# A change to a kernel

A Trainium2 kernel in raw Bass. Each change is traced through the code before it is run; then its result is given, and at the end why.

## The inputs

From the reference program:

~~~python
kernel_name = 'mk_gnn_resnorm_d1_gnn_r64_7cd2ed'
_drawn_inputs = setup_inputs
def setup_inputs(seed: int=0):
    np.random.seed(seed)
    _w = jnp.asarray
    def _rec_inputs():
        import jax
        import jax.numpy as jnp
        _gk = jax.random.key(seed)
        x = -0.0001006 + 1 * jax.random.normal(jax.random.fold_in(_gk, 1), (100000, 96), jnp.float32)
        src = jax.random.randint(jax.random.fold_in(_gk, 2), (25000,), 0, 100000, jnp.int32)
        dst = jnp.minimum((100000 * jax.random.uniform(jax.random.fold_in(_gk, 3), (25000,)) ** 2.0).astype(jnp.int32), 99999)
        _o = jnp.argsort(dst, stable=True)
        src = src[_o]
        dst = dst[_o]
        edge_attr_32 = 0.000196303 + 1.00016 * jax.random.normal(jax.random.fold_in(_gk, 11), (25000, 32), jnp.float32)
        return (x, src, dst, edge_attr_32)
    x, src, dst, edge_attr_32 = _rec_inputs()
    def _L0_gnn_setup():
        import jax, jax.numpy as jnp
        import numpy as np
        N, E = (50000, 12500)
        DIN = DOUT = 96
        DE = 32
        def _egnn_conv(x, src, dst, edge_attr, W_msg, W_edge, W_root, b):
            msg = x[src] @ W_msg + edge_attr @ W_edge
            agg = jax.ops.segment_max(msg, dst, num_segments=x.shape[0])
            agg = jnp.where(jnp.isneginf(agg), 0.0, agg)
            return agg + x @ W_root + b
        key = jax.random.key(seed)
        ks = jax.random.split(key, 10)
        rn = lambda k, sh, sc: jax.random.normal(k, sh, jnp.float32) * sc
        return {'X': rn(ks[0], (N, DIN), 1.0), 'edge_index': jax.random.randint(ks[1], (2, E), 0, N, jnp.int32), 'edge_attr': rn(ks[2], (E, DE), 1.0), 'W1_msg': rn(ks[3], (DIN, DOUT), DIN ** (-0.5)), 'W1_edge': rn(ks[4], (DE, DOUT), DE ** (-0.5)), 'W1_root': rn(ks[5], (DIN, DOUT), DIN ** (-0.5)), 'b1': jnp.zeros((DOUT,), jnp.float32), 'W2_msg': rn(ks[6], (DOUT, DOUT), DOUT ** (-0.5)), 'W2_edge': rn(ks[7], (DE, DOUT), DE ** (-0.5)), 'W2_root': rn(ks[8], (DOUT, DOUT), DOUT ** (-0.5)), 'b2': jnp.zeros((DOUT,), jnp.float32)}
    _L0_gnn_all = _L0_gnn_setup()
    _L0_gnn_in = {k: v for k, v in _L0_gnn_all.items() if k in ('W1_msg', 'W1_edge', 'W1_root', 'b1', 'W2_msg', 'W2_edge', 'W2_root', 'b2')}
    del _L0_gnn_all
    return {'x': x, 'src': src, 'dst': dst, 'edge_attr_32': edge_attr_32, 'L0_gnn_W1_msg': _L0_gnn_in['W1_msg'], 'L0_gnn_W1_edge': _L0_gnn_in['W1_edge'], 'L0_gnn_W1_root': _L0_gnn_in['W1_root'], 'L0_gnn_b1': _L0_gnn_in['b1'], 'L0_gnn_W2_msg': _L0_gnn_in['W2_msg'], 'L0_gnn_W2_edge': _L0_gnn_in['W2_edge'], 'L0_gnn_W2_root': _L0_gnn_in['W2_root'], 'L0_gnn_b2': _L0_gnn_in['b2']}
def setup_inputs(seed=0):
    import zlib
    import numpy as np
    out = dict(_drawn_inputs(seed))
    spreads = {'L0_gnn_b1': (0.0, 0.1), 'L0_gnn_b2': (0.0, 0.1)}
    factors = {}
    for name, (base, spread) in spreads.items():
        noise = np.random.default_rng([zlib.crc32(name.encode()), seed]).standard_normal(out[name].shape)
        drawn = base * np.exp(spread * noise) if base else spread * noise
        out[name] = jnp.asarray(drawn.astype(out[name].dtype))
    for name, factor in factors.items():
        out[name] = (out[name] * factor).astype(out[name].dtype)
    return out
~~~

## The kernel

This version passes the check below. Parts that the changes do not touch are left out, as marked.

~~~python
from contextlib import ExitStack
import concourse.bass as bass
from concourse import mybir
N, E, D, DE = 100000, 25000, 96, 32
P = 128
Q = 4
GE = P * Q
G = -(-E // GE)
EP = G * GE
R = 8
CN = P * R
C = -(-(N + 1) // CN)
NP = C * CN
HR = R // 2
HN = CN // 2
BK = EP // P
FLT_MAX = 3.4028234663852886e38
SLOPE = 0.01
EPS = 1e-5
assert C == 2 * G and G % 2 == 1 and HN == GE and EP > E
ALU = mybir.AluOpType
ACT = mybir.ActivationFunctionType
# ... lines 23 to 35 stand in the diff
        def sb(name, shape, dt=F32):
            return ctx.enter_context(nc.sbuf_tensor(name, shape, dt))
        def sem(name):
            return ctx.enter_context(nc.semaphore(name))
# ... lines 40 to 43 left out
        root_src = nc.dram_tensor("root_src", [G, D, GE], F32).ap()
        h1_dst = nc.dram_tensor("h1_dst", [G, D, GE], F32).ap()
        wm = [sb("wm1", [P, D]), sb("wm2", [P, D])]
        wr1 = sb("wr1", [D, D])
        wr2 = sb("wr2", [D + 1, D])
        b1c = sb("b1c", [D, 1])
        ident = sb("ident", [P, P])
# ... lines 51 to 76 left out
        C2 = sb("C2", [P, 2, HR, D])
        Y = sb("Y", [P, 2, R, D])
# ... lines 79 to 85 stand in the diff
        XDT = sb("XDT", [D, 2, GE])
        SB = sb("SB", [P, 2, GE], I32)
        GEQ = sb("GEQ", [P, 2, GE])
        RUN = sb("RUN", [D, 2, GE])
        SC = sb("SC", [D, 2, GE])
        RT = sb("RT", [D, 2, GE])
        HD = sb("HD", [D + 1, 2, GE])
        ROW = sb("ROW", [P, 2, Q, D])
        CE = sb("CE", [P, 2, Q, D])
        YE = sb("YE", [P, G * Q, D])
        STE = sb("STE", [P, Q, 6])
        MVE = sb("MVE", [P, 2, Q, 2])
        SDE = sb("SDE", [P, 2, Q])
        RSE = sb("RSE", [P, Q])
# ... lines 100 to 103 left out
        p_src, p_dst, p_msg, p_row, p_look = ps("p_src"), ps("p_dst"), ps("p_msg"), ps("p_row"), ps("p_look")
        def turned(t):
            return t.rearrange("m (q p) -> m p q", q=Q)
        def in_order(t):
            return t.rearrange("m (p q) -> m p q", q=Q)
        def rows4(t):
            return t[:, 0:Q * D].rearrange("p (q f) -> p q f", q=Q)
# ... lines 111 to 114 left out
        ea_in = sem2("ea_in")
        run_in = sem2("run_in")
        srcs_in = sem2("srcs_in")
        root_in = sem2("root_in")
        hd_in = sem2("hd_in")
        xg_in = sem2("xg_in")
        xd_in = sem2("xd_in")
        runs_out = sem("runs_out")
        zero_out = sem("zero_out")
        row_out = sem2("row_out")
        root_out = sem2("root_out")
        hd_out = sem2("hd_out")
# ... lines 127 to 134 left out
        look_set = sem("look_set")
# ... lines 136 to 145 left out
        c2_leaky = sem("c2_leaky")
        y_sum = sem("y_sum")
# ... lines 148 to 153 stand in the diff
        dst_turned = sem("dst_turned")
        xs_ready = sem("xs_ready")
        xdt_ready = sem("xdt_ready")
        msg_mm = sem("msg_mm")
        root_mm = sem("root_mm")
        rootd_mm = sem("rootd_mm")
        root_act = sem("root_act")
        geq_ready = sem("geq_ready")
# ... lines 162 to 164 left out
        scanned = sem("scanned")
        hd_sum = sem("hd_sum")
        hd_ready = sem("hd_ready")
        row_turned = sem("row_turned")
        row_ready = sem("row_ready")
        agg_sum = sem("agg_sum")
        c2e_mm = sem("c2e_mm")
        c2e_act = sem("c2e_act")
        c2e_leaky = sem("c2e_leaky")
        ye_sum = sem("ye_sum")
        stats_e = sem("stats_e")
        mean_var_e = sem("mean_var_e")
        std_e = sem("std_e")
# ... lines 178 to 190 stand in the diff
            sp.dma_start(dsti[:], dst_q).then_inc(index_in, 16)
            sp.dma_start(dstn[:], dst_next_q).then_inc(index_in, 16)
# ... lines 193 to 195 left out
            sp.dma_start(wm[0][0:D, :], w1_msg).then_inc(weights_in, 16)
            sp.dma_start(wm[0][D:P, :], w1_edge).then_inc(weights_in, 16)
            sp.dma_start(wm[1][0:D, :], w2_msg).then_inc(weights_in, 16)
            sp.dma_start(wm[1][D:P, :], w2_edge).then_inc(weights_in, 16)
            sp.dma_start(wr1[:], w1_root).then_inc(weights_in, 16)
            sp.dma_start(wr2[0:D, :], w2_root).then_inc(weights_in, 16)
            sp.dma_start(wr2[D:D + 1, :], b2).then_inc(weights_in, 16)
            sp.dma_start(b1c[:], b1).then_inc(weights_in, 16)
# ... lines 204 to 208 left out
            def load_dense(c):
                if c.past(1):
                    sp.wait_ge(x_turned, c.n * 2 - 2)
                sp.dma_start(XT[:, c.par, :], xcols[:, bass.ds(c.n * CN, CN)]).then_inc(xt_in[c.par], 16)
            def load_edges(s, g):
                if s.past(1):
                    sp.wait_ge(msg_mm, s.n - 1)
                sp.dma_start(XS[D:P, s.par, :], ea_t[:, bass.ds(g.n * GE, GE)]).then_inc(ea_in[s.par], 16)
                if s.past(1):
                    sp.wait_ge(scanned, s.n - 1)
                sp.dma_start(RUN[:, s.par, :], same_run[bass.ds(g.n * GE, GE)].partition_broadcast(D))\
                  .then_inc(run_in[s.par], 16)
            def store_dense(c):
                sp.wait_ge(y_ready, c.n + 1)
                sp.dma_start(out[bass.ds(c.n * CN, CN), :].rearrange("(p r) f -> p (r f)", p=P),
                             Y[:, c.par, :, :].rearrange("p r f -> p (r f)")).then_inc(y_out[c.par], 16)
            def store_a(g):
                sp.wait_ge(xd_in[g.par], (g.turn + 1) * 16 * Q)
                sp.dma_start(YE[:, bass.ds(g.n * Q, Q), :].rearrange("p q f -> p (q f)"),
                             XD[:, g.par, :, :].rearrange("p q f -> p (q f)")).then_inc(xd_kept[g.par], 16)
                sp.wait_ge(root_act, g.n + 1)
                sp.dma_start(root_src[bass.ds(g.n, 1), :, :].rearrange("g d e -> d (g e)"),
                             RT[:, g.par, :]).then_inc(root_out[g.par], 16)
                sp.wait_ge(hd_ready, g.n + 1)
                sp.dma_start(h1_dst[bass.ds(g.n, 1), :, :].rearrange("g d e -> d (g e)"),
                             HD[0:D, g.par, :]).then_inc(hd_out[g.par], 16)
# ... lines 235 to 262 stand in the diff
                sp.dma_start(RT[:, g.par, :], root_src[bass.ds(g.n, 1), :, :].rearrange("g d e -> d (g e)"))\
                  .then_inc(root_in[g.par], 16)
                if g.past(1):
# ... lines 266 to 283 stand in the diff
        def _(pool):
            tick_pool = pool.alloc_register("tick_pool")
# ... lines 286 to 288 left out
            pool.memset(ident[:], 0.0).then_inc(ident_set, 1)
            pool.wait_ge(ident_set, 2)
            pool.affine_select(out=ident[:], in_=ident[:], compare_op=ALU.not_equal, fill=1.0, base=0,
                               pattern=[[-1, P]], channel_multiplier=1).then_inc(ident_set, 1)
            pool.wait_ge(index_in, 48)
            def gather(to, rows, idx, par, bound, done):
                for q in range(Q):
                    pool.indirect_dma_start(
# ... lines 297 to 304 stand in the diff
                pool.tensor_copy(idx_s[:, g.par, :], srci[:, bass.ds(g.n * Q, Q)]).then_inc(idx_copied, 1)
                pool.tensor_copy(idx_d[:, g.par, :], dsti[:, bass.ds(g.n * Q, Q)]).then_inc(idx_copied, 1)
                if g.past(1):
                    pool.wait_ge(src_turned, g.n - 1)
                pool.wait_ge(idx_copied, g.n * 2 + 2)
                pool.reg_add(tick_pool, tick_pool, 1)
                gather(XG, xrows, idx_s, g.par, NP - 1, xg_in)
                if g.past(1):
                    pool.wait_ge(xd_kept[g.par], g.turn * 16)
# ... lines 314 to 338 stand in the diff
                pool.wait_ge(idx_copied, g.n + 3 * G + 1)
                pool.wait_ge(staged[g.par], (g.turn + 1) * 16)
                pool.reg_add(tick_pool, tick_pool, 1)
                for q in range(Q):
                    pool.indirect_dma_start(
# ... lines 344 to 350 stand in the diff
        def _(pe):
            pe.wait_ge(weights_in, 128)
            pe.wait_ge(ident_set, 3)
            def h1_half(c, h):
                if h == 0:
                    pe.wait_ge(xt_in[c.par], (c.turn + 1) * 16)
                if c.past(0) or h:
# ... lines 358 to 370 stand in the diff
                for r in range(HR):
                    last = pe.matmul(p_c2[:, r * D:(r + 1) * D], H1[:, h, r * P:(r + 1) * P], wr2[:],
                                     start=True, stop=True)
                last.then_inc(c2_mm, 1)
            def look_up(g, j):
                if g.past(0) or j:
                    pe.wait_ge(le_counted, g.n * 2 + j)
                    pe.wait_ge(sg_counted, g.n * 2 + j)
                for i in range(2):
                    q = 2 * j + i
                    last = pe.matmul(p_look[:, i * (BK + 1):(i + 1) * (BK + 1)], GEQ[:, g.par, q::Q], steps[:],
                                     start=True, stop=True)
                last.then_inc(looked, 1)
            def turn_group(src, par, to, done):
# ... lines 385 to 449 stand in the diff
            act.wait_ge(ident_set, 3)
            act.wait_ge(src_set, 1)
            def h1_half(c, h):
                act.wait_ge(h1_mm, c.n * 2 + h + 1)
                if c.past(0):
                    act.wait_ge(c2_mm, c.n * 2 + h - 1)
                act.activation(H1[0:D, h, :], p_h1[0:D, :], ACT.Identity, bias=b1c[:]).then_inc(h1_act, 1)
            def c2_half(c, h):
                act.wait_ge(c2_mm, c.n * 2 + h + 1)
                if c.past(0):
                    act.wait_ge(y_sum, c.n * 2 + h - 1)
                act.activation(C2[:, h, :, :], rows4(p_c2), ACT.Copy, scale=SLOPE).then_inc(c2_act, 1)
            def std_of(c):
                act.wait_ge(mean_var, c.n + 1)
                if c.past(1):
                    act.wait_ge(rstd, c.n - 1)
                act.activation(SD[:, c.par, :], MV[:, c.par, :, 1], ACT.Sqrt, bias=epsc[:]).then_inc(std, 1)
            def signs(g, j):
                act.wait_ge(looked, g.n * 2 + j + 1)
                for i in range(2):
                    t = g.n * Q + 2 * j + i
# ... lines 471 to 525 stand in the diff
            dve.reg_mov(tick_dve, 0)
            chained = [0]
# ... lines 528 to 533 left out
            chain(dve.tensor_scalar(runs[:], runs[:], 2.0, -1.0, ALU.mult, ALU.add))
            dve.tensor_scalar(runs[:], runs[:], FLT_MAX, None, ALU.mult).then_inc(runs_set, 1)
# ... lines 536 to 548 left out
            def leaky(t):
                return dve.scalar_tensor_tensor(out=t, in0=t, scalar=SLOPE, in1=t, op0=ALU.mult, op1=ALU.max)
            def h1_half(c, h):
                dve.wait_ge(h1_act, c.n * 2 + h + 1)
                leaky(H1[0:D, h, :]).then_inc(h1_leaky, 1)
            def c2_half(c, h):
                dve.wait_ge(c2_act, c.n * 2 + h + 1)
                dve.tensor_tensor(C2[:, h, :, :], rows4(p_c2), C2[:, h, :, :], ALU.max).then_inc(c2_leaky, 1)
            def y_half(c, h):
                dve.wait_ge(c2_leaky, c.n * 2 + h + 1)
                dve.wait_ge(x_turned, c.n * 2 + h + 1)
                if h == 0 and c.past(1):
                    dve.wait_ge(y_out[c.par], c.turn * 16)
                dve.tensor_tensor(Y[:, c.par, h * HR:(h + 1) * HR, :], rows4(p_x), C2[:, h, :, :], ALU.add)\
                   .then_inc(y_sum, 1)
            def stats_of(c):
# ... lines 565 to 568 left out
                for r in range(R):
                    last = dve.bn_stats(ST[:, r, :], Y[:, c.par, r, :])
                last.then_inc(stats, 1)
                dve.wait_ge(stats, c.n + 1)
                dve.reg_add(tick_dve, tick_dve, 1)
# ... lines 574 to 587 stand in the diff
                for i in range(2):
                    t = g.n * Q + 2 * j + i
                    at = i * (BK + 1)
                    dve.tensor_scalar(junk_v[:, i, :], p_look[:, at:at + BK], srcf[:, bass.ds(t, 1)], 0.0, ALU.is_le,
                                      ALU.add, accum_out=n_le[:, bass.ds(t, 1)])
                    last = dve.tensor_copy(n_bk[:, bass.ds(t, 1)], p_look[:, at + BK:at + BK + 1])
                last.then_inc(le_counted, 1)
            def scan(s, first):
                dve.wait_ge(msg_mm, s.n + 1)
                dve.wait_ge(run_in[s.par], (s.turn + 1) * 16)
                start = -FLT_MAX if first else SC[:, 1 - s.par, GE - 1:GE]
                if s.past(0):
# ... lines 600 to 638 stand in the diff
            chain(dve.scalar_tensor_tensor(out=found[:], in0=n_le[:], scalar=2.0, in1=n_sg[:], op0=ALU.mult, op1=ALU.add))
            chain(dve.tensor_scalar(found[:], found[:], float(BK), None, ALU.is_gt))
            chain(dve.tensor_tensor(last[:], n_le[:], n_bk[:], ALU.add))
            chain(dve.tensor_scalar(last[:], last[:], float(-1 - EP), None, ALU.add))
            chain(dve.tensor_tensor(last[:], last[:], found[:], ALU.mult))
            dve.tensor_scalar(aggi[:], last[:], float(EP), None, ALU.add).then_inc(aggi_set, 1)
            for par, turns in ((0, G // 2 + 1), (1, G // 2)):
                dve.wait_ge(xd_kept[par], 16 * turns)
            dve.wait_ge(root_mm, G)
            dve.wait_ge(row_turned, G)
# ... lines 649 to 654 stand in the diff
                for q in range(Q):
                    y = YE[:, bass.ds(g.n * Q + q, 1), :]
                    last = dve.tensor_scalar(y, y, MVE[:, g.par, q, 0:1], RSE[:, q:q + 1], ALU.subtract, ALU.mult)
                last.then_inc(ye_ready, 1)
            def leaky_e(g):
                dve.wait_ge(c2e_act, g.n + 1)
                dve.tensor_tensor(CE[:, g.par, :, :], rows4(p_row), CE[:, g.par, :, :], ALU.max)\
                   .then_inc(c2e_leaky, 1)
            def sum_e(g):
                dve.wait_ge(c2e_leaky, g.n + 1)
                dve.tensor_tensor(ye(g), ye(g), CE[:, g.par, :, :], ALU.add).then_inc(ye_sum, 1)
                if g.past(0):
                    dve.wait_ge(mean_var_e, g.n)
                dve.wait_ge(ye_sum, g.n + 1)
                dve.reg_add(tick_dve, tick_dve, 1)
                for q in range(Q):
                    last = dve.bn_stats(STE[:, q, :], YE[:, bass.ds(g.n * Q + q, 1), :])
                last.then_inc(stats_e, 1)
                dve.wait_ge(stats_e, g.n + 1)
                dve.reg_add(tick_dve, tick_dve, 1)
# ... lines 675 to 712 stand in the diff
    import concourse.bacc as bacc
# ... lines 714 to 725 left out
    before = np.concatenate([np.full(1, -1, dst.dtype), dst_p[:EP - 1]])
# ... lines 727 to 749 left out
~~~

## The check

Each version is built for the chip and then run in the instruction-level simulator with its race detector on. The run must end, and the outputs must be finite and agree with the reference within bounds. A version can fail by a data race, a semaphore race, a deadlock, NaN or inf, wrong values, a read of memory that it has not written, or a refusal by the build. The simulator fills memory that was never written with NaN and refuses most reads of bytes that still belong to an earlier tile. The race detector takes semaphore waits and drains, with what follows from them, as order. Queue order serves between TensorE's matmuls and transposes, except in the row-tile case below; on another engine it does not order a compute instruction's write after an earlier compute instruction's read, whatever the distance. It also counts as data races, when nothing orders them, two engines on one PSUM bank and 32-partition quadrant, reads included; two matmuls from different row tiles of one tiling mode into one bank and quadrant; and two Pool instructions in which different Q7 cores both read or both write the same 16 partitions, the cores being counted from each operand's start partition. A wait on an engine's compute instruction covers its earlier compute instructions. Most reads of SBUF or PSUM bytes last written under another tensor's name are refused, padding included.

## Change 1, to the kernel above

~~~diff
--- before.py
+++ after.py
@@ -23,13 +23,18 @@
 F32 = mybir.dt.float32
 I32 = mybir.dt.int32
 class Step:
-    def __init__(self, k, o):
+    def __init__(self, k, o, k0=None):
+        self.k, self.o, self.k0 = k, o, k if k0 is None else k0
         self.n = k * 2 + o
         self.par = o % 2
         self.turn = k + o // 2
-        self.least = o + 2 * (k if isinstance(k, int) else 1)
+        self.looped = k0 is not None
+    def shift(self, d):
+        return Step(self.k, self.o + d, self.k0 if self.looped else None)
     def past(self, d):
-        return self.least > d
+        return 2 * self.k0 + self.o > d
+    def within(self, count):
+        return self.looped or 0 <= self.n < count
 def build(nc, xrows, xcols, ea_t, src_q, dst_q, dst_next_q, src_flat, dst_b, dst_prev_b, dst_shift_b,
           w1_msg, w1_edge, w1_root, b1, w2_msg, w2_edge, w2_root, b2, out):
     with ExitStack() as ctx:
@@ -79,7 +84,8 @@
         ST = sb("ST", [P, R, 6])
         MV = sb("MV", [P, 2, R, 2])
         SD = sb("SD", [P, 2, R])
-        RS = sb("RS", [P, R])
+        RS = sb("RS", [P, 2, R])
+        NM = sb("NM", [P, 2, R])
         XG = sb("XG", [P, 2, Q, D])
         XD = sb("XD", [P, 2, Q, D])
         XS = sb("XS", [P, 2, GE])
@@ -148,6 +154,7 @@
         stats = sem("stats")
         mean_var = sem("mean_var")
         std = sem("std")
+        recip = sem("recip")
         rstd = sem("rstd")
         y_ready = sem("y_ready")
         src_turned = sem("src_turned")
@@ -178,13 +185,14 @@
         rstd_e = sem("rstd_e")
         ye_ready = sem("ye_ready")
         block = ctx.enter_context(nc.Block())
-        def all_groups(eng, slot, first=0):
-            slot(0, 0)
-            slot(0, 1)
-            with eng.Fori(1, G // 2) as k:
-                slot(k, 0)
-                slot(k, 1)
-            slot(G // 2, 0)
+        def run_slots(eng, slot, ahead, behind):
+            for n in range(2 * ahead):
+                slot(Step(n // 2, n % 2))
+            with eng.Fori(ahead, G // 2) as k:
+                slot(Step(k, 0, ahead))
+                slot(Step(k, 1, ahead))
+            for n in range(G - 1, G + behind):
+                slot(Step(n // 2, n % 2))
         @block.sync
         def _(sp):
             sp.dma_start(srci[:], src_q).then_inc(index_in, 16)
@@ -235,28 +243,31 @@
                 sp.wait_ge(row_ready, g.n + 1)
                 sp.dma_start(table1[bass.ds(g.n * GE, GE), :].rearrange("(p q) f -> p (q f)", p=P),
                              ROW[:, g.par, :, :].rearrange("p q f -> p (q f)")).then_inc(row_out[g.par], 16)
-            def slot_a(k, o):
-                s = Step(k, o)
-                load_dense(s)
-                load_edges(s, s)
-                if s.past(1):
-                    sp.wait_ge(geq_ready, s.n - 1)
-                sp.dma_start(SB[:, s.par, :], src_flat[bass.ds(s.n * GE, GE)].partition_broadcast(P))\
-                  .then_inc(srcs_in[s.par], 16)
-                if s.past(0):
-                    before = Step(k, o - 1)
-                    store_a(before)
-                    if before.past(0):
-                        store_dense(Step(k, o - 2))
-            all_groups(sp, slot_a)
-            last = Step(G // 2, 0)
-            store_a(last)
+            def load_sources(g):
+                if g.past(1):
+                    sp.wait_ge(geq_ready, g.n - 1)
+                sp.dma_start(SB[:, g.par, :], src_flat[bass.ds(g.n * GE, GE)].partition_broadcast(P))\
+                  .then_inc(srcs_in[g.par], 16)
+            load_dense(Step(0, 0))
+            load_sources(Step(0, 0))
+            def slot_a(s):
+                if s.within(G):
+                    load_dense(s.shift(1))
+                    load_edges(s, s)
+                if s.shift(1).within(G):
+                    load_sources(s.shift(1))
+                if s.shift(-1).within(G):
+                    store_a(s.shift(-1))
+                    if s.within(G):
+                        store_dense(s.shift(-1))
+            run_slots(sp, slot_a, 1, 1)
             for par, turns in ((0, G // 2 + 1), (1, G // 2)):
                 sp.wait_ge(root_out[par], 16 * turns)
                 sp.wait_ge(hd_out[par], 16 * turns)
-            def slot_b(k, o):
-                s, g = Step(k, o + G), Step(k, o)
-                load_dense(s)
+            def slot_b(g):
+                s = g.shift(G)
+                if g.within(G - 1):
+                    load_dense(s.shift(1))
                 load_edges(s, g)
                 if g.past(1):
                     sp.wait_ge(agg_sum, g.n - 1)
@@ -266,18 +277,16 @@
                     sp.wait_ge(c2e_mm, g.n - 1)
                 sp.dma_start(HD[0:D, g.par, :], h1_dst[bass.ds(g.n, 1), :, :].rearrange("g d e -> d (g e)"))\
                   .then_inc(hd_in[g.par], 16)
-                store_dense(Step(k, o + G - 2))
-            all_groups(sp, slot_b)
-            store_dense(Step(G - 1, 0))
+                store_dense(s.shift(-1))
+            run_slots(sp, slot_b, 1, 0)
             store_dense(Step(G - 1, 1))
-            def slot_c(k, o):
-                g = Step(k, o)
+            def slot_c(g):
                 sp.wait_ge(ye_ready, g.n + 1)
                 if g.past(1):
                     sp.wait_ge(scattered[g.par], g.turn * 16 * Q)
                 sp.dma_start(OUTR[:, g.par, :, :].rearrange("p q f -> p (q f)"),
                              YE[:, bass.ds(g.n * Q, Q), :].rearrange("p q f -> p (q f)")).then_inc(staged[g.par], 16)
-            all_groups(sp, slot_c)
+            run_slots(sp, slot_c, 1, 0)
             for par in (0, 1):
                 sp.wait_ge(y_out[par], 16 * G)
         @block.gpsimd
@@ -297,8 +306,7 @@
                         out=to[:, par, q, :], out_offset=None, in_=rows,
                         in_offset=bass.IndirectOffsetOnAxis(ap=idx[:, par, q:q + 1], axis=0),
                         bounds_check=bound, oob_is_err=False).then_inc(done[par], 16)
-            def slot_a(k, o):
-                g = Step(k, o)
+            def slot_a(g):
                 if g.past(1):
                     pool.wait_ge(xg_in[g.par], g.turn * 16 * Q)
                     pool.wait_ge(xd_in[g.par], g.turn * 16 * Q)
@@ -314,25 +322,24 @@
                     pool.wait_ge(dst_turned, g.n - 1)
                 pool.reg_add(tick_pool, tick_pool, 1)
                 gather(XD, xrows, idx_d, g.par, NP - 1, xd_in)
-            all_groups(pool, slot_a)
+            run_slots(pool, slot_a, 1, 0)
             for par, turns in ((0, G // 2 + 1), (1, G // 2)):
                 pool.wait_ge(row_out[par], 16 * turns)
             pool.wait_ge(zero_out, 16)
             pool.wait_ge(aggi_set, 1)
-            def slot_b(k, o):
-                s, g = Step(k, o + G), Step(k, o)
+            def slot_b(g):
+                s = g.shift(G)
                 pool.wait_ge(xg_in[s.par], s.turn * 16 * Q)
                 pool.tensor_copy(idx_s[:, s.par, :], aggi[:, bass.ds(g.n * Q, Q)]).then_inc(idx_copied, 1)
                 pool.wait_ge(idx_copied, g.n + 2 * G + 1)
                 pool.wait_ge(src_turned, s.n - 1)
                 pool.reg_add(tick_pool, tick_pool, 1)
                 gather(XG, table1, idx_s, s.par, EP, xg_in)
-            all_groups(pool, slot_b)
+            run_slots(pool, slot_b, 1, 0)
             for par in (0, 1):
                 pool.wait_ge(y_out[par], 16 * G)
             pool.wait_ge(outi_set, 1)
-            def slot_c(k, o):
-                g = Step(k, o)
+            def slot_c(g):
                 if g.past(1):
                     pool.wait_ge(scattered[g.par], g.turn * 16 * Q)
                 pool.tensor_copy(idx_o[:, g.par, :], outi[:, bass.ds(g.n * Q, Q)]).then_inc(idx_copied, 1)
@@ -344,7 +351,7 @@
                         out=out, out_offset=bass.IndirectOffsetOnAxis(ap=idx_o[:, g.par, q:q + 1], axis=0),
                         in_=OUTR[:, g.par, q, :], in_offset=None,
                         bounds_check=NP - 1, oob_is_err=False).then_inc(scattered[g.par], 16)
-            all_groups(pool, slot_c)
+            run_slots(pool, slot_c, 1, 0)
             for par, turns in ((0, G // 2 + 1), (1, G // 2)):
                 pool.wait_ge(scattered[par], 16 * Q * turns)
         @block.tensor
@@ -358,13 +365,14 @@
                     pe.wait_ge(h1_act, c.n * 2 + h)
                 pe.matmul(p_h1[0:D, :], wr1[:], XT[:, c.par, h * HN:(h + 1) * HN], start=True, stop=True)\
                   .then_inc(h1_mm, 1)
-            def c2_half(c, h):
+            def x_half(c, h):
                 if c.past(0) or h:
                     pe.wait_ge(y_sum, c.n * 2 + h)
                 for r in range(HR):
                     last = pe.transpose(p_x[:, r * D:(r + 1) * D],
                                         XT[:, c.par, h * HN + r * P:h * HN + (r + 1) * P], ident[0:D, 0:D])
                 last.then_inc(x_turned, 1)
+            def c2_half(c, h):
                 pe.wait_ge(h1_leaky, c.n * 2 + h + 1)
                 if c.past(0) or h:
                     pe.wait_ge(c2_leaky, c.n * 2 + h)
@@ -385,65 +393,82 @@
                 for q in range(Q):
                     last = pe.transpose(to[0:D, q * P:(q + 1) * P], src[:, par, q, :], ident[:])
                 last.then_inc(done, 1)
-            def slot_a(k, o):
-                g = Step(k, o)
-                pe.wait_ge(xg_in[g.par], (g.turn + 1) * 16 * Q)
-                if g.past(0):
-                    pe.wait_ge(root_act, g.n)
-                turn_group(XG, g.par, p_src, src_turned)
-                pe.wait_ge(xd_in[g.par], (g.turn + 1) * 16 * Q)
-                if g.past(0):
-                    pe.wait_ge(hd_sum, g.n)
-                turn_group(XD, g.par, p_dst, dst_turned)
-                h1_half(g, 0)
-                pe.wait_ge(geq_ready, g.n + 1)
-                pe.wait_ge(look_set, 1)
-                look_up(g, 0)
-                pe.wait_ge(xs_ready, g.n + 1)
-                pe.wait_ge(ea_in[g.par], (g.turn + 1) * 16)
-                if g.past(0):
-                    pe.wait_ge(scanned, g.n)
-                pe.matmul(p_msg[0:D, :], wm[0][:], XS[:, g.par, :], start=True, stop=True).then_inc(msg_mm, 1)
-                pe.matmul(p_src[0:D, :], wr1[:], XS[0:D, g.par, :], start=True, stop=True).then_inc(root_mm, 1)
-                pe.wait_ge(xdt_ready, g.n + 1)
-                pe.matmul(p_dst[0:D, :], wr1[:], XDT[:, g.par, :], start=True, stop=True).then_inc(rootd_mm, 1)
-                c2_half(g, 0)
-                h1_half(g, 1)
-                look_up(g, 1)
-                pe.wait_ge(scanned, g.n + 1)
-                if g.past(0):
-                    pe.wait_ge(row_ready, g.n)
-                for q in range(Q):
-                    last = pe.transpose(p_row[:, q * D:(q + 1) * D], SC[:, g.par, q::Q], ident[0:D, 0:D])
-                last.then_inc(row_turned, 1)
-                c2_half(g, 1)
-            all_groups(pe, slot_a)
+            h1_half(Step(0, 0), 0)
+            def slot_a(s):
+                g = s.shift(-1)
+                if s.within(G):
+                    c2_half(s, 0)
+                    h1_half(s, 1)
+                if g.within(G):
+                    pe.wait_ge(xs_ready, g.n + 1)
+                    pe.wait_ge(ea_in[g.par], (g.turn + 1) * 16)
+                    if g.past(0):
+                        pe.wait_ge(scanned, g.n)
+                    pe.matmul(p_msg[0:D, :], wm[0][:], XS[:, g.par, :], start=True, stop=True).then_inc(msg_mm, 1)
+                    pe.matmul(p_src[0:D, :], wr1[:], XS[0:D, g.par, :], start=True, stop=True).then_inc(root_mm, 1)
+                    pe.wait_ge(xdt_ready, g.n + 1)
+                    pe.matmul(p_dst[0:D, :], wr1[:], XDT[:, g.par, :], start=True, stop=True).then_inc(rootd_mm, 1)
+                if s.within(G):
+                    x_half(s, 0)
+                    pe.wait_ge(geq_ready, s.n + 1)
+                    pe.wait_ge(look_set, 1)
+                    look_up(s, 0)
+                    c2_half(s, 1)
+                    h1_half(s.shift(1), 0)
+                    look_up(s, 1)
+                if g.within(G):
+                    pe.wait_ge(scanned, g.n + 1)
+                    if g.past(0):
+                        pe.wait_ge(row_ready, g.n)
+                    for q in range(Q):
+                        last = pe.transpose(p_row[:, q * D:(q + 1) * D], SC[:, g.par, q::Q], ident[0:D, 0:D])
+                    last.then_inc(row_turned, 1)
+                if s.within(G):
+                    pe.wait_ge(xg_in[s.par], (s.turn + 1) * 16 * Q)
+                    if s.past(0):
+                        pe.wait_ge(root_act, s.n)
+                    turn_group(XG, s.par, p_src, src_turned)
+                    pe.wait_ge(xd_in[s.par], (s.turn + 1) * 16 * Q)
+                    if s.past(0):
+                        pe.wait_ge(hd_sum, s.n)
+                    turn_group(XD, s.par, p_dst, dst_turned)
+                    x_half(s, 1)
+            run_slots(pe, slot_a, 1, 1)
             pe.wait_ge(root_act, G)
             pe.wait_ge(row_ready, G)
-            def slot_b(k, o):
-                s, g = Step(k, o + G), Step(k, o)
-                pe.wait_ge(xg_in[s.par], (s.turn + 1) * 16 * Q)
-                if g.past(0):
-                    pe.wait_ge(agg_sum, g.n)
-                turn_group(XG, s.par, p_src, src_turned)
-                h1_half(s, 0)
-                c2_half(s, 0)
-                pe.wait_ge(xs_ready, s.n + 1)
-                pe.wait_ge(ea_in[s.par], (s.turn + 1) * 16)
-                pe.wait_ge(scanned, s.n)
-                pe.matmul(p_msg[0:D, :], wm[1][:], XS[:, s.par, :], start=True, stop=True).then_inc(msg_mm, 1)
-                h1_half(s, 1)
-                c2_half(s, 1)
-                pe.wait_ge(scanned, s.n + 1)
-                pe.wait_ge(hd_in[g.par], (g.turn + 1) * 16)
-                if g.past(0):
-                    pe.wait_ge(c2e_leaky, g.n)
-                for q in range(Q):
-                    to = p_row[:, q * D:(q + 1) * D]
-                    pe.matmul(to, HD[:, g.par, q * P:(q + 1) * P], wr2[:], start=True, stop=False)
-                    last = pe.matmul(to, SC[:, s.par, q::Q], ident[0:D, 0:D], start=False, stop=True)
-                last.then_inc(c2e_mm, 1)
-            all_groups(pe, slot_b)
+            def slot_b(s):
+                c, g = s.shift(G), s.shift(-1)
+                if s.within(G):
+                    c2_half(c, 0)
+                    h1_half(c, 1)
+                if g.within(G):
+                    e = g.shift(G)
+                    pe.wait_ge(xs_ready, e.n + 1)
+                    pe.wait_ge(ea_in[e.par], (e.turn + 1) * 16)
+                    pe.wait_ge(scanned, e.n)
+                    pe.matmul(p_msg[0:D, :], wm[1][:], XS[:, e.par, :], start=True, stop=True).then_inc(msg_mm, 1)
+                if s.within(G):
+                    x_half(c, 0)
+                    c2_half(c, 1)
+                    if s.within(G - 1):
+                        h1_half(c.shift(1), 0)
+                    pe.wait_ge(xg_in[c.par], (c.turn + 1) * 16 * Q)
+                    if s.past(0):
+                        pe.wait_ge(agg_sum, s.n)
+                    turn_group(XG, c.par, p_src, src_turned)
+                if g.within(G):
+                    pe.wait_ge(scanned, e.n + 1)
+                    pe.wait_ge(hd_in[g.par], (g.turn + 1) * 16)
+                    if g.past(0):
+                        pe.wait_ge(c2e_leaky, g.n)
+                    for q in range(Q):
+                        to = p_row[:, q * D:(q + 1) * D]
+                        pe.matmul(to, HD[:, g.par, q * P:(q + 1) * P], wr2[:], start=True, stop=False)
+                        last = pe.matmul(to, SC[:, e.par, q::Q], ident[0:D, 0:D], start=False, stop=True)
+                    last.then_inc(c2e_mm, 1)
+                if s.within(G):
+                    x_half(c, 1)
+            run_slots(pe, slot_b, 1, 1)
         @block.scalar
         def _(act):
             act.wait_ge(weights_in, 128)
@@ -471,55 +496,73 @@
                     last = act.activation(junk_a[:, i, :], p_look[:, i * (BK + 1):i * (BK + 1) + BK], ACT.Sign,
                                           bias=nsrcf[:, bass.ds(t, 1)], accum_out=n_sg[:, bass.ds(t, 1)])
                 last.then_inc(sg_counted, 1)
-            def slot_a(k, o):
-                g = Step(k, o)
-                act.wait_ge(src_turned, g.n + 1)
-                if g.past(1):
-                    act.wait_ge(root_mm, g.n - 1)
-                act.activation(in_order(XS[0:D, g.par, :]), turned(p_src[0:D, :]), ACT.Copy).then_inc(xs_ready, 1)
-                act.wait_ge(dst_turned, g.n + 1)
-                if g.past(1):
-                    act.wait_ge(rootd_mm, g.n - 1)
-                act.activation(XDT[:, g.par, :], p_dst[0:D, :], ACT.Copy).then_inc(xdt_ready, 1)
-                h1_half(g, 0)
-                if g.past(0):
-                    std_of(Step(k, o - 1))
-                signs(g, 0)
-                act.wait_ge(root_mm, g.n + 1)
-                if g.past(1):
-                    act.wait_ge(root_out[g.par], g.turn * 16)
-                act.activation(RT[:, g.par, :], p_src[0:D, :], ACT.Identity, bias=b1c[:]).then_inc(root_act, 1)
-                c2_half(g, 0)
-                h1_half(g, 1)
-                signs(g, 1)
-                act.wait_ge(row_turned, g.n + 1)
-                if g.past(1):
-                    act.wait_ge(row_out[g.par], g.turn * 16)
-                act.activation(ROW[:, g.par, :, :], rows4(p_row), ACT.Copy).then_inc(row_ready, 1)
-                c2_half(g, 1)
-            all_groups(act, slot_a)
+            def normalise(c):
+                act.wait_ge(rstd, c.n + 1)
+                for r in range(R):
+                    y = Y[:, c.par, r, :]
+                    last = act.activation(y, y, ACT.Identity, bias=NM[:, c.par, r:r + 1], scale=RS[:, c.par, r:r + 1])
+                last.then_inc(y_ready, 1)
+            h1_half(Step(0, 0), 0)
+            def slot_a(s):
+                g = s.shift(-1)
+                if s.within(G):
+                    if s.past(0):
+                        std_of(g)
+                    c2_half(s, 0)
+                    h1_half(s, 1)
+                if g.within(G):
+                    act.wait_ge(root_mm, g.n + 1)
+                    if g.past(1):
+                        act.wait_ge(root_out[g.par], g.turn * 16)
+                    act.activation(RT[:, g.par, :], p_src[0:D, :], ACT.Identity, bias=b1c[:]).then_inc(root_act, 1)
+                if s.within(G):
+                    signs(s, 0)
+                    if s.past(0):
+                        normalise(g)
+                    c2_half(s, 1)
+                    h1_half(s.shift(1), 0)
+                    signs(s, 1)
+                if g.within(G):
+                    act.wait_ge(row_turned, g.n + 1)
+                    if g.past(1):
+                        act.wait_ge(row_out[g.par], g.turn * 16)
+                    act.activation(ROW[:, g.par, :, :], rows4(p_row), ACT.Copy).then_inc(row_ready, 1)
+                if s.within(G):
+                    act.wait_ge(src_turned, s.n + 1)
+                    if s.past(1):
+                        act.wait_ge(root_mm, s.n - 1)
+                    act.activation(in_order(XS[0:D, s.par, :]), turned(p_src[0:D, :]), ACT.Copy).then_inc(xs_ready, 1)
+                    act.wait_ge(dst_turned, s.n + 1)
+                    if s.past(1):
+                        act.wait_ge(rootd_mm, s.n - 1)
+                    act.activation(XDT[:, s.par, :], p_dst[0:D, :], ACT.Copy).then_inc(xdt_ready, 1)
+            run_slots(act, slot_a, 1, 1)
             def std_e_of(g):
                 act.wait_ge(mean_var_e, g.n + 1)
                 if g.past(1):
                     act.wait_ge(rstd_e, g.n - 1)
                 act.activation(SDE[:, g.par, :], MVE[:, g.par, :, 1], ACT.Sqrt, bias=epsc[:]).then_inc(std_e, 1)
-            def slot_b(k, o):
-                s, g = Step(k, o + G), Step(k, o)
-                h1_half(s, 0)
-                std_of(Step(k, o + G - 1))
-                if g.past(1):
-                    std_e_of(Step(k, o - 2))
-                c2_half(s, 0)
-                h1_half(s, 1)
-                c2_half(s, 1)
-                act.wait_ge(c2e_mm, g.n + 1)
-                if g.past(1):
-                    act.wait_ge(ye_sum, g.n - 1)
-                act.activation(CE[:, g.par, :, :], rows4(p_row), ACT.Copy, scale=SLOPE).then_inc(c2e_act, 1)
-            all_groups(act, slot_b)
-            std_of(Step(G - 1, 1))
-            std_e_of(Step(G // 2 - 1, 1))
-            std_e_of(Step(G // 2, 0))
+            def slot_b(s):
+                c, g = s.shift(G), s.shift(-1)
+                if s.within(G + 1):
+                    std_of(c.shift(-1))
+                if s.shift(-3).within(G):
+                    std_e_of(s.shift(-3))
+                if s.within(G):
+                    c2_half(c, 0)
+                    h1_half(c, 1)
+                if s.within(G + 1):
+                    normalise(c.shift(-1))
+                if s.within(G):
+                    c2_half(c, 1)
+                    if s.within(G - 1):
+                        h1_half(c.shift(1), 0)
+                if g.within(G):
+                    act.wait_ge(c2e_mm, g.n + 1)
+                    if g.past(1):
+                        act.wait_ge(ye_sum, g.n - 1)
+                    act.activation(CE[:, g.par, :, :], rows4(p_row), ACT.Copy, scale=SLOPE).then_inc(c2e_act, 1)
+            run_slots(act, slot_b, 2, 3)
         @block.vector
         def _(dve):
             tick_dve = dve.alloc_register("tick_dve")
@@ -574,14 +617,14 @@
                 for r in range(R):
                     last = dve.bn_aggr(MV[:, c.par, r, :], ST[:, r, :])
                 last.then_inc(mean_var, 1)
-            def normalise(c):
+            def rstd_of(c):
                 dve.wait_ge(std, c.n + 1)
-                dve.reciprocal(RS[:], SD[:, c.par, :]).then_inc(rstd, 1)
-                dve.wait_ge(rstd, c.n + 1)
-                for r in range(R):
-                    y = Y[:, c.par, r, :]
-                    last = dve.tensor_scalar(y, y, MV[:, c.par, r, 0:1], RS[:, r:r + 1], ALU.subtract, ALU.mult)
-                last.then_inc(y_ready, 1)
+                if c.past(1):
+                    dve.wait_ge(y_ready, c.n - 1)
+                dve.reciprocal(RS[:, c.par, :], SD[:, c.par, :]).then_inc(recip, 1)
+                dve.wait_ge(recip, c.n + 1)
+                dve.scalar_tensor_tensor(out=NM[:, c.par, :], in0=MV[:, c.par, :, 0], scalar=-1.0,
+                                         in1=RS[:, c.par, :], op0=ALU.mult, op1=ALU.mult).then_inc(rstd, 1)
             def counts(g, j):
                 dve.wait_ge(looked, g.n * 2 + j + 1)
                 dve.wait_ge(sg_counted, g.n * 2 + j + 1)
@@ -600,39 +643,51 @@
                     dve.wait_ge(scanned, s.n)
                 dve.tensor_tensor_scan(SC[:, s.par, :], RUN[:, s.par, :], p_msg[0:D, :], start, ALU.min, ALU.max)\
                    .then_inc(scanned, 1)
-            def slot_a(k, o):
-                g = Step(k, o)
+            def reach(g):
                 dve.wait_ge(srcs_in[g.par], (g.turn + 1) * 16)
                 if g.past(1):
                     dve.wait_ge(looked, g.n * 2 - 2)
                 dve.tensor_scalar(GEQ[:, g.par, :], SB[:, g.par, :], pivot[:], None, ALU.is_ge)\
                    .then_inc(geq_ready, 1)
-                h1_half(g, 0)
-                counts(g, 0)
-                if g.past(1):
-                    dve.wait_ge(row_turned, g.n - 1)
-                scan(g, isinstance(g.n, int) and g.n == 0)
-                c2_half(g, 0)
-                y_half(g, 0)
-                dve.wait_ge(rootd_mm, g.n + 1)
-                dve.wait_ge(scanned, g.n + 1)
-                if g.past(1):
-                    dve.wait_ge(hd_out[g.par], g.turn * 16)
-                dve.scalar_tensor_tensor(
-                    out=HD[0:D, g.par, :].rearrange("m (q p) -> m q p", q=Q),
-                    in0=p_dst[0:D, :].rearrange("m (q p) -> m q p", q=Q), scalar=b1c[:],
-                    in1=SC[:, g.par, :].rearrange("m (p q) -> m q p", q=Q),
-                    op0=ALU.add, op1=ALU.add).then_inc(hd_sum, 1)
-                h1_half(g, 1)
-                counts(g, 1)
-                dve.wait_ge(hd_sum, g.n + 1)
-                leaky(HD[0:D, g.par, :]).then_inc(hd_ready, 1)
-                c2_half(g, 1)
-                if g.past(0):
-                    normalise(Step(k, o - 1))
-                y_half(g, 1)
-                stats_of(g)
-            all_groups(dve, slot_a)
+            reach(Step(0, 0))
+            h1_half(Step(0, 0), 0)
+            def slot_a(s):
+                g = s.shift(-1)
+                if s.within(G):
+                    if s.past(0):
+                        rstd_of(g)
+                    c2_half(s, 0)
+                    h1_half(s, 1)
+                if g.within(G):
+                    if g.past(1):
+                        dve.wait_ge(row_turned, g.n - 1)
+                    scan(g, not g.past(0))
+                if s.within(G):
+                    y_half(s, 0)
+                if g.within(G):
+                    dve.wait_ge(rootd_mm, g.n + 1)
+                    dve.wait_ge(scanned, g.n + 1)
+                    if g.past(1):
+                        dve.wait_ge(hd_out[g.par], g.turn * 16)
+                    dve.scalar_tensor_tensor(
+                        out=HD[0:D, g.par, :].rearrange("m (q p) -> m q p", q=Q),
+                        in0=p_dst[0:D, :].rearrange("m (q p) -> m q p", q=Q), scalar=b1c[:],
+                        in1=SC[:, g.par, :].rearrange("m (p q) -> m q p", q=Q),
+                        op0=ALU.add, op1=ALU.add).then_inc(hd_sum, 1)
+                if s.within(G):
+                    counts(s, 0)
+                if g.within(G):
+                    dve.wait_ge(hd_sum, g.n + 1)
+                    leaky(HD[0:D, g.par, :]).then_inc(hd_ready, 1)
+                if s.within(G):
+                    c2_half(s, 1)
+                    h1_half(s.shift(1), 0)
+                    counts(s, 1)
+                    if s.shift(1).within(G):
+                        reach(s.shift(1))
+                    y_half(s, 1)
+                    stats_of(s)
+            run_slots(dve, slot_a, 1, 1)
             dve.wait_ge(sg_counted, 2 * G)
             dve.wait_ge(le_counted, 2 * G)
             found, last = outf, srcf
@@ -649,6 +704,8 @@
             def ye(g):
                 return YE[:, bass.ds(g.n * Q, Q), :]
             def normalise_e(g):
+                if g.past(0):
+                    dve.wait_ge(ye_ready, g.n)
                 dve.wait_ge(std_e, g.n + 1)
                 dve.reciprocal(RSE[:], SDE[:, g.par, :]).then_inc(rstd_e, 1)
                 dve.wait_ge(rstd_e, g.n + 1)
@@ -675,38 +732,39 @@
                 for q in range(Q):
                     last = dve.bn_aggr(MVE[:, g.par, q, :], STE[:, q, :])
                 last.then_inc(mean_var_e, 1)
-            def slot_b(k, o):
-                s, g = Step(k, o + G), Step(k, o)
-                dve.wait_ge(src_turned, s.n + 1)
-                dve.wait_ge(root_in[g.par], (g.turn + 1) * 16)
-                dve.wait_ge(msg_mm, s.n - 1)
-                dve.tensor_tensor(in_order(XS[0:D, s.par, :]), turned(p_src[0:D, :]), in_order(RT[:, g.par, :]),
-                                  ALU.add).then_inc(agg_sum, 1)
-                h1_half(s, 0)
-                dve.wait_ge(agg_sum, g.n + 1)
-                leaky(XS[0:D, s.par, :]).then_inc(xs_ready, 1)
-                c2_half(s, 0)
-                if g.past(1):
-                    normalise_e(Step(k, o - 2))
-                y_half(s, 0)
-                h1_half(s, 1)
-                if g.past(1):
-                    dve.wait_ge(c2e_mm, g.n - 1)
-                scan(s, isinstance(g.n, int) and g.n == 0)
-                c2_half(s, 1)
-                normalise(Step(k, o + G - 1))
-                y_half(s, 1)
-                if g.past(0):
-                    leaky_e(Step(k, o - 1))
-                stats_of(s)
-                if g.past(0):
-                    sum_e(Step(k, o - 1))
-            all_groups(dve, slot_b)
-            normalise(Step(G - 1, 1))
-            normalise_e(Step(G // 2 - 1, 1))
-            leaky_e(Step(G // 2, 0))
-            sum_e(Step(G // 2, 0))
-            normalise_e(Step(G // 2, 0))
+            def slot_b(s):
+                c, g = s.shift(G), s.shift(-1)
+                if s.within(G + 1):
+                    rstd_of(c.shift(-1))
+                if s.shift(-2).within(G):
+                    leaky_e(s.shift(-2))
+                if s.within(G):
+                    c2_half(c, 0)
+                    h1_half(c, 1)
+                if g.within(G):
+                    if g.past(1):
+                        dve.wait_ge(c2e_mm, g.n - 1)
+                    scan(g.shift(G), not g.past(0))
+                if s.within(G):
+                    y_half(c, 0)
+                if s.shift(-2).within(G):
+                    sum_e(s.shift(-2))
+                if s.shift(-3).within(G):
+                    normalise_e(s.shift(-3))
+                if s.within(G):
+                    c2_half(c, 1)
+                    if s.within(G - 1):
+                        h1_half(c.shift(1), 0)
+                    dve.wait_ge(src_turned, c.n + 1)
+                    dve.wait_ge(root_in[s.par], (s.turn + 1) * 16)
+                    dve.wait_ge(msg_mm, c.n - 1)
+                    dve.tensor_tensor(in_order(XS[0:D, c.par, :]), turned(p_src[0:D, :]), in_order(RT[:, s.par, :]),
+                                      ALU.add).then_inc(agg_sum, 1)
+                    y_half(c, 1)
+                    dve.wait_ge(agg_sum, s.n + 1)
+                    leaky(XS[0:D, c.par, :]).then_inc(xs_ready, 1)
+                    stats_of(c)
+            run_slots(dve, slot_b, 2, 3)
 def kernel(x, src, dst, edge_attr_32, L0_gnn_W1_msg, L0_gnn_W1_edge, L0_gnn_W1_root, L0_gnn_b1,
            L0_gnn_W2_msg, L0_gnn_W2_edge, L0_gnn_W2_root, L0_gnn_b2):
     import numpy as np
~~~

### Trace

1. Hunks in order.
- `Step` gains `k0`, `shift`, `within`, and `past` becomes `2 * self.k0 + self.o > d`.
- `RS` becomes `[P, 2, R]`, and `NM` and semaphore `recip` are new.
- `all_groups` becomes `run_slots(eng, slot, ahead, behind)`.
- SP: dense and source loads move one slot ahead, and `store_a` runs on `s.shift(-1)`.
- Pool: `Step` is passed in.
- PE: `x_half` is split from `c2_half`, and edge work lags one slot (p_msg, p_src, p_dst, p_row).
- ACT: `normalise` arrives on ACT, and RT/ROW writes use `g = s.shift(-1)`.
- DVE: `rstd_of`, `reach`, lagged scan and HD work, and a `slot_b` with lags up to 3.

2. Constants. GE = 512, G = 49, EP = 25088, CN = 1024, C = 98, BK = 196, G // 2 = 24. With `ahead` 1, `run_slots` emits n = 0, 1 statically, loops k = 1..23 (n = 2..47), then emits n = 48 up to 48 + behind. With `ahead` 2 it emits 0..3, loops k = 2..23 (4..47), then goes on from 48. Every slot number occurs once. `shift` of a negative offset: o = -1 gives par 1, turn k - 1, n = 2k - 1, all consistent.

3. Does one-slot-ahead work start without a cycle? SP issues `load_dense(0)`, `load_sources(0)`, then in slot 0 `load_dense(1)`, edges 0, sources 1. PE slot 0: `c2_half(0,0)` needs h1_leaky 1, which DVE gives through its pre-loop `h1_half`. `look_up(0,0)` needs geq_ready 1, from `reach(Step(0, 0))`. `look_up(0,1)` needs le_counted and sg_counted 1. DVE reaches `counts(0,0)` after `y_half(0,0)`, which needs x_turned 1 from `x_half(0,0)`, earlier on PE. `x_half(0,1)` needs y_sum 1, already given. Slot 0 ends.

4. Slot 1: ACT `std_of(0)` needs mean_var 1, from DVE's end of slot 0. DVE `rstd_of(0)` needs std 1. PE's msg matmul for g = 0 needs xs_ready 1, from the end of ACT slot 0. ACT writes RT for g = 0 after root_mm 1, so SP `store_a(0)` proceeds, then `store_dense(0)` after y_ready 1 from ACT `normalise(0)`. DVE `y_half(2,0)` needs y_out[0] at 16, which that store supplies. Pool at g = 2 needs xd_kept[0] at 16, also from `store_a(0)`. No cycle shows.

5. New operands. `NM` is written by `scalar_tensor_tensor` from MV and RS after `dve.wait_ge(recip, c.n + 1)`. ACT reads NM and RS as [P, 1] bias and scale after `act.wait_ge(rstd, c.n + 1)`; per-partition bias and scale are legal for ACTIVATE by the Trainium skill's page "ScalarE: Activation LUTs". The value is y*rs - mean*rs, the same normalisation. Closed.

6. What does `past` return on a shifted looped step? Slot A on ACT uses `run_slots(act, slot_a, 1, 1)`, so k0 = 1. For o = 0, g = Step(k, -1, 1) and `2 * self.k0 + self.o` = 1. So `g.past(0)` is true, but `g.past(1)` is 1 > 1, false. It is evaluated while building the loop body, once for every trip. At k = 1, g.n = 1 and leaving out the wait is right. At k = 2, g.n = 3, at k = 23, g.n = 45: the same body has no wait. For o = 1, g = Step(k, 0, 1), the sum is 2, and the wait is present. So every odd g from 3 to 45 loses every wait guarded by `g.past(1)`. The odd g = 47 comes at static n = 48, where Step(24, -1) has 2*24 - 1 = 47 and keeps it.

7. Which waits go? ACT: `act.wait_ge(root_out[g.par], g.turn * 16)` before RT, `act.wait_ge(row_out[g.par], g.turn * 16)` before ROW. DVE: `dve.wait_ge(row_turned, g.n - 1)` before the scan, `dve.wait_ge(hd_out[g.par], g.turn * 16)` before HD, and `y_ready` in `rstd_of`.

8. Is SC covered otherwise? scan(3) overwrites SC[:, 1], read by PE's transposes for g = 1 in slot 2. DVE in slot 4 first passes `c2_half(4,0)`, which waits c2_act, which ACT gives after c2_mm for (4,0), a PE instruction later than those transposes. A wait on an engine's compute instruction covers its earlier compute instructions, so it is ordered. `rstd_of(3)` overwrites RS/NM[:, 1], read by ACT `normalise(1)`. DVE's `y_half(3,0)` waited y_out[1] at 16, whose DMA followed `sp.wait_ge(y_ready, 2)`. Ordered.

9. Is RT covered otherwise? SP `store_a(1)`, in slot 2, issues a DMA reading `RT[:, g.par, :]` with par 1 and increments root_out[1]. ACT, in slot 4 with g = 3, waits `root_mm` 4 and then writes RT[:, 1]. The ACT waits on root_out so far are for g = 2: root_out[0] at 16, the store of g = 0. row_out[0] at 16 likewise covers g = 0 only. Nothing waits on root_out[1] inside the loop; SP does so only after slot A. Root_mm 4 comes from PE, which waits xs_ready and ea_in, neither of them a completion of the RT store.

10. Could a later DMA's completion stand for it? `store_dense(1)` is issued after `store_a(1)` on the same SP queue, and DVE waits y_out[1] at 16 in `y_half(3,0)`, before ACT's write in slot 4 by the c2 chain. That would order the two only if completions on the queue were in issue order. The Trainium skill's page "DMA: Bandwidth & Descriptors" states that completion is not FIFO per issuing engine, so y_out says nothing about root_out. The check takes semaphore waits and drains as order, and neither covers this DMA read. The access pair is unordered.

11. HD and ROW have the same fault. DVE at g = 3 writes HD[0:D, 1] without hd_out[1] at 16, while the h1_dst store of g = 1 may read it. ACT at g = 3 writes ROW[:, 1] without row_out[1] at 16, while the table1 store of g = 1 may read it.

12. Remaining places. Slot B on ACT and DVE has `ahead` 2: g = shift(-1) at o = 0 gives 3, so `past(1)` holds. `s.shift(-3)` gives 1 at o = 0 and drops `rstd_e` for `std_e_of`; SDE's reader, the reciprocal for g - 2, sits in an earlier DVE slot and c2_half's chain covers it. PE slot B uses only `past(0)`. `load_dense` stops at chunk 97 by `g.within(G - 1)`. The pipeline tail n = 49..51 covers `normalise_e` for 46..48. No deadlock is found.

13. Weighing. No cycle, illegal operand or unwritten read is found. The missing root_out, hd_out and row_out waits for odd groups 3 to 45 are certain in the emitted code and leave an SBUF write unordered with a DMA read. RT or HD at g = 3 is the first pair met. The values may well come out right, but the detector should report a data race. The doubt left is whether queue completion is credited by the detector.

Verdict before the run: it fails with a data race (chance of passing: 12 in 100).

### Result

The version passed the check.

## Why change 1 passed

A near version failed with a data race:

~~~text
RaceCondition: Single-core race (core 0)
WRITE(RSE) without proper synchronization with prior op READ(RSE) which is DVE instruction #3834, but this WRITE is only synchronized with DVE instructions through #3833.
Prior Instruction I-3253 : DVE TensorScalarPtr wait:S[rstd_e]>=48 out=[dt.float32@YE_set+18048:[[18816, 128], [1, 96]]] in=[dt.float32@YE_set+18048:[[18816, 128], [1, 96]], dt.float32@MVE_set+8:[[16, 128], [1, 1]], dt.float32@RSE_set:[[4, 128], [1, 1]]] op0=AluOpType.subtract reverse0=False op1=AluOpType.mult reverse1=False apply_transpose=False is_tensor_scalar_addr=False is_scalar_tensor_tensor=False is_tensor_tensor_scan=False negate_second_output=False 
[cut]
~~~

From that version to this one:

~~~diff
--- before.py
+++ after.py
@@ -705,4 +705,6 @@
                 return YE[:, bass.ds(g.n * Q, Q), :]
             def normalise_e(g):
+                if g.past(0):
+                    dve.wait_ge(ye_ready, g.n)
                 dve.wait_ge(std_e, g.n + 1)
                 dve.reciprocal(RSE[:], SDE[:, g.par, :]).then_inc(rstd_e, 1)
~~~

The spot where the near version failed is the single buffer `RSE`. `normalise_e` runs for group 47 in slot 50 and for group 48 in slot 51. In slot 51 `rstd_of`, `leaky_e` and `sum_e` are all switched off, so no DVE wait from them lies between the last reads of `RSE` and the next `dve.reciprocal(RSE[:], ...)`. The wait on `std_e` does not help, since its chain starts at `sum_e(48)`, which is issued before `normalise_e(47)`. The added `dve.wait_ge(ye_ready, g.n)` waits for 48, the increment on group 47's last `tensor_scalar`.

The near version lacks that line. Its message fits group 47, q = 0: `rstd_e` at 48, and YE offset 18048 = (47 * 4) * 96. It says the write of `RSE` is ordered only through #3833, while the read is #3834. The deciding rule is the check's: DVE queue order does not order a write after an earlier read. In the kernel before the change, `leaky_e` and `sum_e` for the last group, with their waits, stood between the two `normalise_e` calls.

The trace in hindsight. Step 10 decided the forecast wrongly. It found that `store_dense(1)` follows `store_a(1)` on SP and that `y_half(3,0)` waits on `y_out`, then rejected this by the skill page's completion rule. The check says a wait on an engine's compute instruction covers its earlier compute instructions, which says nothing of DMAs; likely the detector also lets the wait on `store_dense(1)`'s completion cover the earlier stores of `store_a(1)` on the same SP queue. ACT inherits it in `c2_half(4,0)` through `y_sum` at 7, and DVE waits directly, so RT, ROW and HD are covered. The near version's message, from group 47 of slot B, shows slot A raising no earlier report.

Step 11 repeats the error of step 10 for HD and ROW. Steps 6 and 7 are right that the waits vanish for odd g from 3 to 45, and the passing version has that gap. Step 7's list is short by one: slot A's `std_of(g)` also loses `act.wait_ge(rstd, c.n - 1)`. The earlier `act.wait_ge(rstd, c.n + 1)` in `normalise` covers it, since `rstd` is incremented after the reciprocal that reads `SD`. The DMA page says completion is not FIFO per issuing engine; on a chip this is not run. Step 12 never visited `RSE` in slots 50 and 51, though `s.within` shows what drops out there. Step 13 is right that the missing waits are certain in the emitted code, but its claim that they leave an SBUF write unordered with a DMA read did not hold in the check.

To carry over. When a pipelined loop's drain slots switch off stages, check each single buffer for the waits those stages supplied between its last read and next write. Where a guarded DMA wait disappears, check whether a wait for the full count of a later DMA of the same queue reaches the writer, and whether that DMA runs on at least as many SDMA engines (k) as the earlier one: by the DMA page a later k = 1 DMA says nothing about an earlier k = 16 one's other engines.
